# Staging of the last four FFN weight blocks and the order of SP loads at the start of the second phase

A Trainium2 kernel in raw Bass, reviewed for correctness before it was run.

## The reference

~~~python
import numpy as np
import jax
import jax.numpy as jnp
def _softmax(x, axis=-1):
    return jax.nn.softmax(x, axis=axis)
def _gelu(x):
    return jax.nn.gelu(x, approximate=True)
def _silu(x):
    return jax.nn.silu(x)
def _sigmoid(x):
    return jax.nn.sigmoid(x)
def _layernorm(x, axis=-1, eps=1e-05):
    m = jnp.mean(x, axis=axis, keepdims=True)
    v = jnp.var(x, axis=axis, keepdims=True)
    return (x - m) / jnp.sqrt(v + eps)
def _scatter_add(tgt, idx, src, axis=0):
    return tgt.at[idx].add(src)
def _segment_sum(src, seg, n):
    return jax.ops.segment_sum(src, seg, n)
kernel_name = 'mk_flamingo_gated_d1_seqx_r2_763abb'
def setup_inputs(seed: int=0):
    np.random.seed(seed)
    _w = jnp.asarray
    def _rec_inputs():
        import jax
        import jax.numpy as jnp
        _rk = jax.random.key(seed)
        x = -0.0003929 + 0.9999 * jax.random.normal(jax.random.fold_in(_rk, 1), (16, 256, 2048), jnp.float32)
        _lenS = 256 - jax.random.randint(jax.random.fold_in(_rk, 7), (16,), 0, max(1, 256 // 4) + 1, jnp.int32)
        _lenS2 = 256 - jax.random.randint(jax.random.fold_in(_rk, 8), (16,), 0, max(1, 256 // 4) + 1, jnp.int32)
        _ctx_1024P = jax.random.normal(jax.random.fold_in(_rk, 11), (16, 16, 512), jnp.float32)
        _ctx_1024c = jax.random.dirichlet(jax.random.fold_in(_rk, 511), 0.3 * jnp.ones((16,), jnp.float32), (16, 256))
        _ctx_1024t = jnp.einsum('bsk,bkd->bsd', _ctx_1024c, _ctx_1024P)
        _ctx_1024t = _ctx_1024t * jax.lax.rsqrt(jnp.mean(jnp.square(_ctx_1024t)) + 1e-12) * 0.953939
        ctx_1024 = -1.39393e-06 + 0.999914 * (_ctx_1024t + 0.3 * jax.random.normal(jax.random.fold_in(_rk, 611), (16, 256, 512), jnp.float32))
        _g = jax.random.normal(jax.random.fold_in(_rk, 9001), (2, 1), jnp.float32)
        _g = jnp.sign(_g) * jnp.maximum(jnp.abs(_g), 1.0) + (_g == 0) * 1.0
        g_xattn = _g[0]
        g_ffn = _g[1]
        return (x, ctx_1024, g_xattn, g_ffn)
    x, ctx_1024, g_xattn, g_ffn = _rec_inputs()
    def _L0_xattn_setup():
        import jax, jax.numpy as jnp
        import numpy as np
        import math
        DIM_V = 256
        key = jax.random.key(seed)
        k1, k2, k3, k4, k5, k6 = jax.random.split(key, 6)
        B, C, N, M = (8, DIM_V, 2048, 512)
        pcd_up = jax.random.normal(k1, (B, C, N), dtype=jnp.float32)
        pcd_down = jax.random.normal(k2, (B, C, M), dtype=jnp.float32)
        s = 1.0 / math.sqrt(C)
        Wq = jax.random.normal(k3, (C, C), dtype=jnp.float32) * s
        Wk = jax.random.normal(k4, (C, C), dtype=jnp.float32) * s
        Wv = jax.random.normal(k5, (C, C), dtype=jnp.float32) * s
        Wskip = jax.random.normal(k6, (C, C), dtype=jnp.float32) * s
        return {'pcd_up': pcd_up, 'pcd_down': pcd_down, 'Wq': Wq, 'Wk': Wk, 'Wv': Wv, 'Wskip': Wskip}
    _L0_xattn_all = _L0_xattn_setup()
    _L0_xattn_in = {k: v for k, v in _L0_xattn_all.items() if k in ('Wq', 'Wk', 'Wv', 'Wskip')}
    del _L0_xattn_all
    def _L0_ffn_setup():
        import jax, jax.numpy as jnp
        import numpy as np
        B_, S, D_IN, D_OUT = (4, 1024, 2048, 2048)
        N, RANK, ALPHA = (8, 16, 32)
        SCALE = ALPHA / RANK
        key = jax.random.key(seed)
        kx, ka, kb, kw, kbias = jax.random.split(key, 5)
        x = jax.random.normal(kx, (B_, S, D_IN), dtype=jnp.float32)
        lora_A = jax.random.normal(ka, (N, RANK, D_IN), dtype=jnp.float32) * (1.0 / np.sqrt(D_IN))
        lora_B = jax.random.normal(kb, (N, D_OUT, RANK), dtype=jnp.float32) * (1.0 / np.sqrt(RANK))
        W = jax.random.normal(kw, (D_OUT, D_IN), dtype=jnp.float32) * (1.0 / np.sqrt(D_IN))
        bias = jax.random.normal(kbias, (D_OUT,), dtype=jnp.float32) * 0.01
        lora_weights = jnp.full((N,), 1.0 / N, dtype=jnp.float32)
        return {'x': x, 'lora_A': lora_A, 'lora_B': lora_B, 'W': W, 'bias': bias, 'lora_weights': lora_weights}
    _L0_ffn_all = _L0_ffn_setup()
    _L0_ffn_in = {k: v for k, v in _L0_ffn_all.items() if k in ('lora_A', 'lora_B', 'W', 'bias', 'lora_weights')}
    del _L0_ffn_all
    return {'x': x, 'ctx_1024': ctx_1024, 'g_xattn': g_xattn, 'g_ffn': g_ffn, 'L0_xattn_Wq': _L0_xattn_in['Wq'], 'L0_xattn_Wk': _L0_xattn_in['Wk'], 'L0_xattn_Wv': _L0_xattn_in['Wv'], 'L0_xattn_Wskip': _L0_xattn_in['Wskip'], 'L0_ffn_lora_A': _L0_ffn_in['lora_A'], 'L0_ffn_lora_B': _L0_ffn_in['lora_B'], 'L0_ffn_W': _L0_ffn_in['W'], 'L0_ffn_bias': _L0_ffn_in['bias'], 'L0_ffn_lora_weights': _L0_ffn_in['lora_weights']}
def reference(x, ctx_1024, g_xattn, g_ffn, L0_xattn_Wq, L0_xattn_Wk, L0_xattn_Wv, L0_xattn_Wskip, L0_ffn_lora_A, L0_ffn_lora_B, L0_ffn_W, L0_ffn_bias, L0_ffn_lora_weights):
    import jax
    import jax.numpy as jnp
    def _L0_xattn_ref(pcd_up, pcd_down, Wq, Wk, Wv, Wskip):
        import jax, jax.numpy as jnp
        import numpy as np
        import math
        DIM_V = 256
        q = jnp.einsum('oc,bcn->bon', Wq, pcd_up)
        k = jnp.einsum('oc,bcm->bom', Wk, pcd_down)
        v = jnp.einsum('oc,bcm->bom', Wv, pcd_down)
        C = q.shape[1]
        scale = jnp.sqrt(jnp.asarray(C, dtype=q.dtype))
        energy = jnp.einsum('bcn,bcm->bnm', q, k) / scale
        attention = jax.nn.softmax(energy, axis=-1)
        x = jnp.einsum('bnm,bcm->bcn', attention, v)
        skip = jnp.einsum('oc,bcn->bon', Wskip, pcd_up)
        return skip + x
    def _L0_ffn_ref(x, lora_A, lora_B, W, bias, lora_weights):
        import jax, jax.numpy as jnp
        import numpy as np
        B_, S, D_IN, D_OUT = (4, 1024, 2048, 2048)
        N, RANK, ALPHA = (8, 16, 32)
        SCALE = ALPHA / RANK
        h = jnp.einsum('bsd,nrd->nbsr', x, lora_A)
        coef = (SCALE * lora_weights)[:, None, None]
        lora_out = jnp.einsum('nbsr,nor->bso', h, lora_B * coef)
        base = jnp.einsum('bsd,od->bso', x, W) + bias
        return base + lora_out
    x = x + jnp.tanh(g_xattn[0]) * _L0_xattn_ref(_layernorm(x, axis=-1), ctx_1024, L0_xattn_Wq, L0_xattn_Wk, L0_xattn_Wv, L0_xattn_Wskip)
    x = x + jnp.tanh(g_ffn[0]) * _L0_ffn_ref(_layernorm(x, axis=-1), L0_ffn_lora_A, L0_ffn_lora_B, L0_ffn_W, L0_ffn_bias, L0_ffn_lora_weights)
    return x
_drawn_inputs = setup_inputs
def setup_inputs(seed=0):
    import zlib
    import numpy as np
    out = dict(_drawn_inputs(seed))
    spreads = {'L0_ffn_lora_weights': (0.125, 0.2)}
    factors = {'L0_ffn_bias': 8.0}
    for name, (base, spread) in spreads.items():
        noise = np.random.default_rng([zlib.crc32(name.encode()), seed]).standard_normal(out[name].shape)
        drawn = base * np.exp(spread * noise) if base else spread * noise
        out[name] = jnp.asarray(drawn.astype(out[name].dtype))
    for name, factor in factors.items():
        out[name] = (out[name] * factor).astype(out[name].dtype)
    return out
~~~

## The kernel before

This version passed the check below.

Parts that the change does not touch are left out, as marked.

~~~python
from contextlib import ExitStack
import concourse.bass as bass
from concourse import mybir
F32 = mybir.dt.float32
F16 = mybir.dt.float16
U32 = mybir.dt.uint32
ALU = mybir.AluOpType
ACT = mybir.ActivationFunctionType
AX = mybir.AxisListType
RMAX = bass.bass_isa.ReduceOp.max
P = 128
EXPONENT = 0x7F800000
TINY = 1e-30
EPS = 1e-5
U_EXP = 10
P_EXP = 14
IN_EXP = 6
GV_EXP = -7
W_EXP = 14
LORA_SCALE = 2.0
def flamingo_kernel(nc, x, ctx_in, g_xattn, g_ffn, wq, wk, wv, wskip, lora_a, lora_b, w, bias,
                    lora_weights, out):
    B, C, N = x.shape
    M = ctx_in.shape[2]
    NADAPT, RANK, D = lora_a.shape
    O = w.shape[0]
    CT = C // P
    MT = M // P
    CH = 512
    NQ = N // CH
    TPC = CH // P
    TPB = N // P
    KT = D // P
    OC = O // CH
    ST = B * C // P
    XPB = CT * NQ
    assert CT == 2 and MT == 4 and NQ == 4 and TPC == 4 and NADAPT * RANK == P
    x1_dram = nc.dram_tensor("x1_scratch", [B, C, N], F32, kind="Internal").ap()
    x_rows = x.rearrange("b (t p) n -> b p t n", p=P)
    x1_rows = x1_dram.rearrange("b (t p) n -> b p t n", p=P)
    x1_tiles = x1_dram.rearrange("b (t p) n -> (b t) p n", p=P)
    out_tiles = out.rearrange("b (t p) n -> (b t) p n", p=P)
    ctx_rows = ctx_in.rearrange("b (t p) m -> b p t m", p=P)
    with ExitStack() as outer:
        def sem(name):
            return outer.enter_context(nc.semaphore(name))
        def keep(name, shape, dt):
            return outer.enter_context(nc.sbuf_tensor(name, shape, dt))
        ident = keep("ident", [P, P], F32)
        xring = keep("xring", [P, 4, D], F32)
        u2 = keep("u2", [P, D], F32)
        bt = keep("bt", [P, O], F32)
        biasg = keep("biasg", [P, O], F32)
        tg = keep("tg", [P, 2], F32)
        coef = keep("coef", [P, 1], F32)
        wabs = keep("wabs", [P, O * D // (P * 1024)], F32)
        minus_half = keep("minus_half", [P, 2], F32)
        idle_pool = keep("idle_pool", [P, 1], F32)
        idle_dve = keep("idle_dve", [P, 1], F32)
        fscale = keep("fscale", [P, 1], F32)
        a_ffn = keep("a_ffn", [P, 1], F32)
        a_nat = xring[:, 1, :]
        w_stage = [t.rearrange("p (t d) -> p t d", t=4)
                   for t in (xring[:, 2, :], xring[:, 3, :], xring[:, 0, :], u2[:, :])]
        b_nat = u2[:, :].rearrange("p (t n r) -> p t n r", n=NADAPT, r=RANK)
        s_ident0 = sem("s_ident0")
        s_ident = sem("s_ident")
        s_lora_in = sem("s_lora_in")
        s_wstage = [sem(f"s_wstage{i}") for i in range(4)]
        def stage_of(blk):
            return blk % 4 if blk < 12 else blk % 2
        def load_w_block(eng, blk):
            oc, db = blk // 4, blk % 4
            src = w[oc * CH:(oc + 1) * CH, db * 512:(db + 1) * 512].rearrange("(t p) d -> p t d", p=P)
            eng.dma_start(w_stage[stage_of(blk)], src).then_inc(s_wstage[stage_of(blk)], 16)
        with ExitStack() as phase:
            def sb(name, shape, dt):
                return phase.enter_context(nc.sbuf_tensor(name, shape, dt))
            def ps(name):
                return phase.enter_context(nc.psum_tensor(name, [P, CH], F32))
            xb = sb("xb", [P, 2, CT, N], F32)
            uh = sb("uh", [P, CT, N], F16)
            ul = sb("ul", [P, CT, N], F16)
            u32 = sb("u32", [P, CT, CH], F32)
            pf = sb("pf", [P, 4, M], F32)
            pth = sb("pth", [P, 2, MT, CH], F16)
            ptl = sb("ptl", [P, 2, MT, CH], F16)
            ctxr = sb("ctxr", [P, CT, M], F32)
            ctxh = sb("ctxh", [P, CT, M], F16)
            ctxl = sb("ctxl", [P, CT, M], F16)
            gh = sb("gh", [P, 2, CT, M], F16)
            gl = sb("gl", [P, 2, CT, M], F16)
            vh = sb("vh", [P, 2, MT, C], F16)
            vl = sb("vl", [P, 2, MT, C], F16)
            w_nat = sb("w_nat", [P, 4, CT, C], F32)
            wth = sb("wth", [P, 3, CT, C], F16)
            wtl = sb("wtl", [P, 3, CT, C], F16)
            wscan = sb("wscan", [P, 2, 1024], F32)
            wjunk = sb("wjunk", [P, 1024], F32)
            gates = sb("gates", [P, 2], F32)
            wmax = sb("wmax", [P, 3], F32)
            wmaxa = sb("wmaxa", [P, 3], F32)
            wpow = sb("wpow", [P, 3], F32)
            wrec = sb("wrec", [P, 3], F32)
            wscale = sb("wscale", [P, 3], F32)
            c_exp = sb("c_exp", [P, 1], F32)
            c_att = sb("c_att", [P, 1], F32)
            a_skip = sb("a_skip", [P, 1], F32)
            cmax = sb("cmax", [P, 1], F32)
            cmaxa = sb("cmaxa", [P, 1], F32)
            cpow = sb("cpow", [P, 1], F32)
            crec = sb("crec", [P, 1], F32)
            cscale = sb("cscale", [P, 1], F32)
            e_scale = sb("e_scale", [P, 2], F32)
            a_att = sb("a_att", [P, 2], F32)
            fmax = sb("fmax", [P, 3], F32)
            fmaxa = sb("fmaxa", [P, 3], F32)
            fbound = sb("fbound", [P, 2], F32)
            fpow = sb("fpow", [P, 1], F32)
            frec = sb("frec", [P, 1], F32)
            nmax = sb("nmax", [P, 4], F32)
            nbias = sb("nbias", [P, 4], F32)
            rsum = sb("rsum", [P, 4], F32)
            rinv = sb("rinv", [P, 4], F32)
            stats = sb("stats", [P, CT, NQ, 6], F32)
            mv = sb("mv", [P, CT, 2], F32)
            vare = sb("vare", [P, CT], F32)
            rstd = sb("rstd", [P, 2, CT], F32)
            mean = sb("mean", [P, 2, CT], F32)
            ps_e = [ps("ps_e0"), ps("ps_e1")]
            ps_t = [ps("ps_t0"), ps("ps_t1")]
            ps_s = [ps("ps_s0"), ps("ps_s1")]
            ps_a = [ps("ps_a0"), ps("ps_a1")]
            ps_gv = [ps_s[0], ps_a[0], ps_s[1], ps_a[1]]
            ps_wt = [ps_t[0], ps_t[1], ps_e[1]]
            s_w_in = [sem("s_wqk_in"), sem("s_wvskip_in")]
            s_gates_in = sem("s_gates_in")
            s_tanh = sem("s_tanh")
            s_half = sem("s_half")
            s_biasg = sem("s_biasg")
# ... lines 141 to 186 left out
            SCANS = O * D // (P * 1024)
            SPB = SCANS // B
            assert SPB == 2
            w_pieces = w.rearrange("o (h d) -> (o h) d", d=1024).rearrange("(n p) d -> n p d", p=P)
            LAG = 7
            def piece(b, par, s, first):
                if first and s < LAG:
                    return None
                q, rest = divmod(s - LAG if s >= LAG else s - LAG + TPB, 2 * CT)
                return (b, par, q, rest // 2, rest % 2) if s >= LAG else (b - 1, 1 - par, q, rest // 2, rest % 2)
            GV = {9: 0, 10: 1, 11: 2, 12: 3}
            def batches(emit, eng):
# ... lines 199 to 203 left out
            with nc.Block() as block:
                @block.sync
                def _(sp):
# ... lines 207 to 225 left out
                    def load_ffn_weights():
                        sp.dma_start(a_nat, lora_a.rearrange("n r d -> (n r) d")).then_inc(s_lora_in, 16)
                        for n in range(NADAPT):
                            sp.dma_start(coef[n * RANK:(n + 1) * RANK, :],
                                         lora_weights[n:n + 1].rearrange("(a n) -> a n", a=1).to_broadcast([RANK, 1])
                                         ).then_inc(s_lora_in, 16)
                        load_w_block(sp, 0)
                        load_w_block(sp, 1)
                        load_w_block(sp, 2)
                        for n in range(NADAPT):
                            sp.dma_start(b_nat[:, :, n, :], lora_b[n].rearrange("(p t) r -> p t r", p=P)
# ... lines 237 to 304 left out
                def _(act):
# ... lines 306 to 311 left out
                    def gv_high(b, par, k):
                        act.wait_ge(s_gv_ps, 4 * b + k + 1)
                        dst = gh[:, par, k, :] if k < 2 else \
                            vh[:, par, 2 * k - 4:2 * k - 2, :].rearrange("p t c -> p (t c)")
                        nc.scalar.activation(dst, ps_gv[k][:, :], ACT.Copy, scale=2.0 ** GV_EXP).then_inc(s_gvh, 1)
# ... lines 317 to 362 left out
                    def emit(b, par, first, last):
                        for s in range(TPB):
# ... lines 365 to 371 left out
                            if s == 2:
                                u_high(b, 2, None if first else XPB * b - 2)
                            if s == 6:
                                u_high(b, 3, None if first else XPB * b)
                            if not last and s == 5:
                                ctx_high(b + 1)
# ... lines 378 to 381 left out
                            if s in (4, 11):
                                scan(b, 0 if s == 4 else 1, last and s == 11)
                    batches(emit, act)
                    p_normalise(TPB * B - 1, TPB - 1)
# ... lines 386 to 388 left out
                def _(dve):
# ... lines 390 to 444 left out
                    def gv_low(b, par, k):
                        dve.wait_ge(s_gvh, 4 * b + k + 1)
                        dst, hi = (gl[:, par, k, :], gh[:, par, k, :]) if k < 2 else \
                            (vl[:, par, 2 * k - 4:2 * k - 2, :].rearrange("p t c -> p (t c)"),
                             vh[:, par, 2 * k - 4:2 * k - 2, :].rearrange("p t c -> p (t c)"))
# ... lines 450 to 471 left out
                    def add_piece(what):
# ... lines 473 to 475 left out
                        if not is_att:
                            dve.wait_ge(s_skip, n + 1)
                            nc.vector.scalar_tensor_tensor(out=x1, in0=ps_s[ct][:, :], scalar=a_skip[:, 0:1],
                                                           in1=x1, op0=ALU.mult, op1=ALU.add).then_inc(s_skip_add, 1)
                        else:
                            dve.wait_ge(s_att, n + 1)
                            dve.wait_ge(s_skip_add, n + 1)
# ... lines 483 to 527 left out
                    def emit(b, par, first, last):
                        for s in range(TPB):
                            j = TPB * b + s
                            if s - 1 in GV:
                                if last:
                                    bt_quarter(GV[s - 1])
                                else:
                                    gv_low(b + 1, 1 - par, GV[s - 1])
                            row_max(b, par, s)
# ... lines 537 to 594 left out
                    STATS = {3: 0, 6: 1, 9: 2, 11: 3}
# ... lines 596 to 604 left out
                @block.tensor
                def _(pe):
                    def split_product(dst, terms, finish):
                        ops = [(lo_l if k == 2 else hi_l, lo_r if k == 1 else hi_r)
                               for (hi_l, lo_l), (hi_r, lo_r) in terms for k in range(3)]
                        for n, (lhs, rhs) in enumerate(ops):
                            ins = nc.tensor.matmul(dst, lhs, rhs, start=n == 0, stop=n == len(ops) - 1)
                        if finish is not None:
                            ins.then_inc(finish, 1)
                    pe.wait_ge(s_w_in[0], 32)
                    for k in range(CT):
                        for o in range(CT):
                            ins = nc.tensor.matmul(ps_wt[0][:, k * C:(k + 1) * C], w_nat[:, 1, o, k * P:(k + 1) * P],
                                                   w_nat[:, 0, o, :], start=o == 0, stop=o == CT - 1)
                    ins.then_inc(s_wt_ps, 1)
                    pe.wait_ge(s_ident, 1)
                    pe.wait_ge(s_w_in[1], 32)
                    for i in (1, 2):
                        for k in range(CT):
# ... lines 624 to 627 left out
                    def g_or_v(b, par, k):
                        if k == 0:
                            pe.wait_ge(s_ctxl, b + 1)
                        if k < 2:
                            rows = slice(k * P, (k + 1) * P)
                            split_product(ps_gv[k][:, :],
                                          [((wth[:, 0, t, rows], wtl[:, 0, t, rows]), (ctxh[:, t, :], ctxl[:, t, :]))
                                           for t in range(CT)], s_gv_ps)
                        else:
                            for i in range(2):
                                rows = slice((2 * k - 4 + i) * P, (2 * k - 3 + i) * P)
                                split_product(ps_gv[k][:, i * C:(i + 1) * C],
                                              [((ctxh[:, t, rows], ctxl[:, t, rows]), (wth[:, 1, t, :], wtl[:, 1, t, :]))
                                               for t in range(CT)], s_gv_ps if i else None)
                    for k in range(4):
                        if k % 2 == 0:
                            pe.wait_ge(s_wtl, k // 2 + 1)
                        g_or_v(0, 0, k)
                    pe.wait_ge(s_wtl, 3)
                    def energy(b, par, s, first):
                        j = TPB * b + s
                        if s % TPC == 0:
                            pe.wait_ge(s_ul, 8 * b + 2 * (s // TPC) + 2)
                        if s == 0:
                            pe.wait_ge(s_gv, 4 * b + 2)
                        if not (first and s < 2):
                            pe.wait_ge(s_exp, j - 1)
                        split_product(ps_e[s % 2][:, :],
                                      [((uh[:, k, s * P:(s + 1) * P], ul[:, k, s * P:(s + 1) * P]),
                                        (gh[:, par, k, :], gl[:, par, k, :])) for k in range(CT)], s_energy)
                    def transpose_p(j, s):
                        pe.wait_ge(s_pn, j + 1)
                        if not (isinstance(j, int) and j < 2):
                            pe.wait_ge(s_ptl, j - 1)
                        for mt in range(MT):
                            ins = nc.tensor.transpose(ps_t[s % 2][:, mt * P:(mt + 1) * P],
                                                      pf[:, s % 4, mt * P:(mt + 1) * P], ident[:, :])
                        ins.then_inc(s_t, 1)
                    def transpose_lora_b(k):
                        if k == 0:
                            pe.wait_ge(s_lora_in, 16 * (1 + 2 * NADAPT))
                        for t in range(4):
                            ins = nc.tensor.transpose(ps_gv[k][:, t * P:(t + 1) * P],
                                                      b_nat[:, 4 * k + t, :, :].rearrange("p n r -> p (n r)"),
                                                      ident[:, :])
                        ins.then_inc(s_gv_ps, 1)
                    def sum_piece(what, first):
                        b, par, q, ct, is_att = what
                        n = XPB * b + CT * q + ct
                        cols = slice(q * CH, (q + 1) * CH)
                        rows = slice(ct * P, (ct + 1) * P)
                        k = 2 * ct + is_att
                        if q == 0 and first:
                            pe.wait_ge(s_gv, k + 1)
                        elif q == 1:
                            pe.wait_ge(s_gv, 4 * (b + 1) + k + 1)
                        else:
                            pe.wait_ge(s_x1 if is_att else s_skip_add, n - 1)
                        if not is_att:
                            split_product(ps_s[ct][:, :],
                                          [((wth[:, 2, t, rows], wtl[:, 2, t, rows]), (uh[:, t, cols], ul[:, t, cols]))
                                           for t in range(CT)], s_skip)
                            return
                        if ct == 0:
                            pe.wait_ge(s_ptl, TPB * b + TPC * (q + 1))
                            if q == 0:
                                pe.wait_ge(s_gv, 4 * b + 4)
                        split_product(ps_a[ct][:, :],
                                      [((vh[:, par, m, rows], vl[:, par, m, rows]),
                                        (pth[:, q % 2, m, :], ptl[:, q % 2, m, :])) for m in range(MT)], s_att)
                    def emit(b, par, first, last):
                        for s in range(TPB):
                            energy(b, par, s, first)
                            if s in GV:
                                k = GV[s]
                                pe.wait_ge(s_x1 if k % 2 else s_skip_add, XPB * b + k // 2 + 1)
                                if last:
                                    transpose_lora_b(k)
                                else:
                                    g_or_v(b + 1, 1 - par, k)
                            if piece(b, par, s, first):
                                sum_piece(piece(b, par, s, first), first)
                            if not (first and s < 2):
                                transpose_p(TPB * b + s - 2, (s - 2) % TPB)
                    batches(emit, pe)
                    for s in range(LAG):
                        sum_piece(piece(B, B % 2, s, False), False)
                        if s < 2:
                            transpose_p(TPB * B + s - 2, TPB + s - 2)
        with ExitStack() as phase:
            def sb(name, shape, dt):
                return phase.enter_context(nc.sbuf_tensor(name, shape, dt))
            def ps(name):
                return phase.enter_context(nc.psum_tensor(name, [P, CH], F32))
            wh = sb("wh", [P, OC * KT, CH], F16)
            wl = sb("wl", [P, OC * KT, CH], F16)
            u2t = sb("u2t", [P, 2, 2, KT, P], F16)
            stats2 = sb("stats2", [P, 4, 6], F32)
            mv2 = sb("mv2", [P, 2], F32)
            vare2 = sb("vare2", [P, 1], F32)
            rstd2 = sb("rstd2", [P, 1], F32)
            GROUPS = P // 32
            ps_w = [ps(f"ps_w{i}") for i in range(4)]
            ps_f = [ps(f"ps_f{i}") for i in range(OC)]
            def turned(r):
                return u2t[:, r % 2, :, :, :].rearrange("p h t n -> p (h t n)").bitcast(F32)
            s_unit = sem("s_unit")
            s_wh = sem("s_wh")
            s_wl = sem("s_wl")
            s_row_in = [sem(f"s_row_in{i}") for i in range(4)]
            s_out_stored = sem("s_out_stored")
            s_stats2 = sem("s_stats2")
            s_aggr2 = sem("s_aggr2")
            s_vare2 = sem("s_vare2")
            s_rstd2 = sem("s_rstd2")
            s_u2 = sem("s_u2")
            s_xbias = sem("s_xbias")
            s_turned = sem("s_turned")
            s_spread = sem("s_spread")
            s_u2h = sem("s_u2h")
            s_u2l = sem("s_u2l")
            s_f = sem("s_f")
            s_out = sem("s_out")
            def rows_part(k):
                return u2[:, :].rearrange("p (j t n) -> p t j n", j=GROUPS, t=KT)[:, 4 * k:4 * k + 4, :, :]
            def split_part(r, lo, k):
                return u2t[:, r % 2, lo, 4 * k:4 * k + 4, :].rearrange("p t (j n) -> p t j n", j=GROUPS)
            ROWS_AT = {10: 0, 11: 1, 12: 2, 13: 3}
            def row_tiles(emit, eng):
                for r in range(4):
                    emit(r, 0, r, r == 0, False)
                with eng.Fori(1, ST // 4 - 1) as i:
                    for r in range(4):
                        emit(4 * i + r, i, r, False, False)
                for r in range(4):
                    emit(ST - 4 + r, ST // 4 - 1, r, False, r == 3)
            with nc.Block() as block:
                @block.sync
                def _(sp):
                    def load_row(i, r):
                        sp.dma_start(xring[:, r, :], x1_tiles[i, :, :]).then_inc(s_row_in[r], 16)
                    def spread(i, r):
                        sp.wait_ge(s_turned, i + 1)
                        for j in range(GROUPS):
                            for g in range(GROUPS):
                                sp.dma_start(u2[g * 32:(g + 1) * 32, j * CH:(j + 1) * CH],
                                             turned(r)[j * 32:(j + 1) * 32, g * CH:(g + 1) * CH]
                                             ).then_inc(s_spread, 16)
                    load_w_block(sp, 3)
                    for blk in range(4, 16):
                        if blk == 15:
                            spread(0, 0)
                        if blk == 14:
                            sp.wait_ge(s_unit, 4 * 11)
                            load_row(0, 0)
                        sp.wait_ge(s_unit, 4 * (blk - 1 if blk >= 14 else blk - 3))
                        load_w_block(sp, blk)
                    sp.wait_ge(s_unit, OC * KT)
                    load_row(1, 1)
                    load_row(2, 2)
                    def emit(i, f, r, first, last):
                        if not (isinstance(i, int) and i + 3 >= ST):
                            if not first:
                                sp.wait_ge(s_out_stored, 16 * i)
                            load_row(i + 3, (r + 3) % 4)
                        if not last:
                            spread(i + 1, r + 1)
                        if last:
                            for oc in range(OC):
                                sp.wait_ge(s_out, OC * i + oc + 1)
                                sp.dma_start(out_tiles[i, :, oc * CH:(oc + 1) * CH],
                                             xring[:, r, oc * CH:(oc + 1) * CH]).then_inc(s_out_stored, 16)
                        else:
                            sp.wait_ge(s_out, OC * (i + 1))
                            sp.dma_start(out_tiles[i, :, :], xring[:, r, :]).then_inc(s_out_stored, 16)
                    row_tiles(emit, sp)
                    sp.wait_ge(s_out_stored, 16 * (ST - 1 + OC))
                @block.gpsimd
                def _(pool):
                    def prepare(i, r):
                        pool.wait_ge(s_vare2, i + 1)
                        nc.gpsimd.tensor_tensor(rstd2[:, :], vare2[:, :], minus_half[:, 0:1],
                                                ALU.pow).then_inc(s_rstd2, 1)
                        pool.wait_ge(s_u2, i + 1)
                        nc.gpsimd.tensor_tensor(xring[:, r, :], xring[:, r, :], biasg[:, :],
                                                ALU.add).then_inc(s_xbias, 1)
                    def emit(i, f, r, first, last):
                        if not last:
                            prepare(i + 1, (r + 1) % 4)
                    prepare(0, 0)
                    row_tiles(emit, pool)
                @block.scalar
                def _(act):
                    def w_high(oc, kt):
                        act.wait_ge(s_unit, KT * oc + kt + 1)
                        nc.scalar.activation(wh[:, bass.ds(KT * oc + kt, 1), :], ps_w[kt % 4][:, None, :],
                                             ACT.Copy, scale=fscale[:, 0:1]).then_inc(s_wh, 1)
                    def u2_high(i, r, ks):
                        for k in ks:
                            if k == 0:
                                act.wait_ge(s_spread, 16 * GROUPS * GROUPS * (i + 1))
                            nc.scalar.activation(split_part(r, 0, k), rows_part(k), ACT.Copy).then_inc(s_u2h, 1)
                    def emit(i, f, r, first, last):
                        if not last:
                            u2_high(i + 1, r + 1, range(4))
                    with act.Fori(0, OC - 1) as oc:
                        for kt in range(KT):
                            w_high(oc, kt)
                    for kt in range(KT):
                        w_high(OC - 1, kt)
                        if kt in ROWS_AT:
                            u2_high(0, 0, [ROWS_AT[kt]])
                    row_tiles(emit, act)
                @block.vector
                def _(dve):
                    def row_stats(i, f, r, qs):
                        if qs[0] == 0:
                            dve.wait_ge(s_row_in[r], 16 * (f + 1))
                        for q in qs:
                            nc.vector.bn_stats(stats2[:, q, :], xring[:, r, q * CH:(q + 1) * CH]).then_inc(s_stats2, 1)
                    def row_aggregate(i):
                        dve.wait_ge(s_stats2, 4 * (i + 1))
                        nc.vector.tensor_copy(idle_dve[:, :], minus_half[:, 0:1])
                        nc.vector.bn_aggr(mv2[:, :], stats2[:, :, :].rearrange("p q s -> p (q s)")).then_inc(s_aggr2, 1)
                        dve.wait_ge(s_aggr2, i + 1)
                        nc.vector.tensor_scalar(vare2[:, :], mv2[:, 1:2], EPS, 2.0 ** (-2 * U_EXP),
                                                ALU.add, ALU.mult).then_inc(s_vare2, 1)
                    def row_normalise(i, r):
                        dve.wait_ge(s_rstd2, i + 1)
                        if isinstance(i, int) and i == 0:
                            dve.wait_ge(s_unit, KT * (OC - 1))
                        else:
                            dve.wait_ge(s_u2l, 4 * i)
                        nc.vector.tensor_scalar(
                            u2[:, :].rearrange("p (g t a) -> p t g a", g=GROUPS, t=KT),
                            xring[:, r, :].rearrange("p (t g a) -> p t g a", g=GROUPS, t=KT),
                            mv2[:, 0:1], rstd2[:, 0:1], ALU.subtract, ALU.mult).then_inc(s_u2, 1)
                        dve.wait_ge(s_u2, i + 1)
                        if not (isinstance(i, int) and i < 2):
                            dve.wait_ge(s_f, OC * (i - 1))
                        nc.vector.transpose(turned(r), u2[:, :]).then_inc(s_turned, 1)
                    def u2_low(i, r, ks):
                        for k in ks:
                            dve.wait_ge(s_u2h, 4 * i + k + 1)
                            nc.vector.tensor_tensor(split_part(r, 1, k), rows_part(k), split_part(r, 0, k),
                                                    ALU.subtract).then_inc(s_u2l, 1)
                    def finish(i, r, oc):
                        dve.wait_ge(s_f, OC * i + oc + 1)
                        if oc == 0:
                            dve.wait_ge(s_xbias, i + 1)
                        o = xring[:, r, oc * CH:(oc + 1) * CH]
                        nc.vector.scalar_tensor_tensor(out=o, in0=ps_f[oc][:, :], scalar=a_ffn[:, 0:1], in1=o,
                                                       op0=ALU.mult, op1=ALU.add).then_inc(s_out, 1)
                    def w_low(oc, kt):
                        dve.wait_ge(s_wh, KT * oc + kt + 1)
                        n = bass.ds(KT * oc + kt, 1)
                        nc.vector.scalar_tensor_tensor(
                            out=wl[:, n, :], in0=ps_w[kt % 4][:, None, :], scalar=fscale[:, 0:1],
                            in1=wh[:, n, :], op0=ALU.mult, op1=ALU.subtract).then_inc(s_wl, 1)
                    with dve.Fori(0, OC - 1) as oc:
                        for kt in range(KT):
                            w_low(oc, kt)
                    for kt in range(KT):
                        w_low(OC - 1, kt)
                        if kt < 2:
                            row_stats(0, 0, 0, (2 * kt, 2 * kt + 1))
                        if kt == 2:
                            row_aggregate(0)
                        if kt == 3:
                            row_normalise(0, 0)
                        if kt in ROWS_AT:
                            u2_low(0, 0, [ROWS_AT[kt]])
                    def emit(i, f, r, first, last):
                        if not last:
                            row_stats(i + 1, f + (1 if r == 3 else 0), (r + 1) % 4, range(4))
                            row_aggregate(i + 1)
                            row_normalise(i + 1, (r + 1) % 4)
                        finish(i, r, 0)
                        if not last:
                            u2_low(i + 1, r + 1, (0, 1))
                        finish(i, r, 1)
                        if not last:
                            u2_low(i + 1, r + 1, (2, 3))
                        finish(i, r, 2)
                        finish(i, r, 3)
                    row_tiles(emit, dve)
                @block.tensor
                def _(pe):
                    def unit(oc, kt):
                        stage = stage_of(4 * (OC - 1) + kt // 4) if isinstance(oc, int) and oc == OC - 1 else kt // 4
                        if kt % 4 == 0:
                            if isinstance(oc, int) and oc == OC - 1:
                                pe.wait_ge(s_wstage[stage], 16 * (OC + kt // 8))
                            else:
                                pe.wait_ge(s_wstage[stage], 16 * (oc + 1))
                        if not (isinstance(oc, int) and oc == 0 and kt < 4):
                            pe.wait_ge(s_wl, KT * oc + kt - 3)
                        for t in range(4):
                            nc.tensor.matmul(ps_w[kt % 4][:, t * P:(t + 1) * P],
                                             w_stage[stage][:, t, (kt % 4) * P:(kt % 4 + 1) * P],
                                             ident[:, :], is_transpose=True, start=t == 0, stop=False)
                        nc.tensor.matmul(ps_w[kt % 4][:, :], a_nat[:, kt * P:(kt + 1) * P],
                                         bt[:, bass.ds(CH * oc, CH)], start=False, stop=True).then_inc(s_unit, 1)
                    for kt in range(KT):
                        unit(0, kt)
                    with pe.Fori(1, OC - 1) as oc:
                        for kt in range(KT):
                            unit(oc, kt)
                    def product(i, r, oc):
                        if oc == 0:
                            pe.wait_ge(s_u2l, 4 * (i + 1))
                        if isinstance(i, int) and i == 0:
                            pe.wait_ge(s_wl, KT * (oc + 1))
                        if not (isinstance(i, int) and i == 0):
                            pe.wait_ge(s_out, OC * (i - 1) + oc + 1)
                        for kt in range(KT):
                            hi, lo = u2t[:, r % 2, 0, kt, :], u2t[:, r % 2, 1, kt, :]
                            n = oc * KT + kt
                            nc.tensor.matmul(ps_f[oc][:, :], hi, wh[:, n, :], start=kt == 0, stop=False)
                            nc.tensor.matmul(ps_f[oc][:, :], hi, wl[:, n, :], start=False, stop=False)
                            ins = nc.tensor.matmul(ps_f[oc][:, :], lo, wh[:, n, :], start=False,
                                                   stop=kt == KT - 1)
                        ins.then_inc(s_f, 1)
                    for kt in range(KT):
                        unit(OC - 1, kt)
                    def emit(i, f, r, first, last):
                        for oc in range(OC):
                            product(i, r, oc)
                    row_tiles(emit, pe)
_INS = ["x", "ctx_1024", "g_xattn", "g_ffn", "L0_xattn_Wq", "L0_xattn_Wk", "L0_xattn_Wv", "L0_xattn_Wskip",
        "L0_ffn_lora_A", "L0_ffn_lora_B", "L0_ffn_W", "L0_ffn_bias", "L0_ffn_lora_weights"]
def kernel(**inputs):
    import numpy as _np
    import concourse.bacc as _bacc
    from concourse import mybir as _mybir
    from concourse.bass_utils import run_bass_kernel_spmd as _run
    nc = _bacc.Bacc("TRN2", target_bir_lowering=False, num_devices=1)
    arrays, args = {}, []
    for name in _INS:
        a = _np.ascontiguousarray(inputs[name])
        arrays[f"in_{name}"] = a
        args.append(nc.dram_tensor(f"in_{name}", a.shape, _mybir.dt.from_np(a.dtype), kind="ExternalInput").ap())
    args.append(nc.dram_tensor("out_0", inputs["x"].shape, _mybir.dt.float32, kind="ExternalOutput").ap())
    flamingo_kernel(nc, *args)
    r = _run(nc, [arrays], core_ids=[0])
    return r.results[0]["out_0"]
~~~

## The change

The change gives the last column group of FFN weights a fifth staging buffer, taken from the half of `u2t` that stays idle until row 1. Block 14 is loaded there as soon as the second phase begins, so it no longer waits for stage 0 to be drained. Block 15 then takes stage 0 as soon as block 12 has been transposed, one block earlier than before. `spread(0, 0)` follows that load, so a wait for the first turned row can no longer hold up the last weight block.

~~~diff
--- before.py
+++ after.py
@@ -65,11 +65,11 @@
         b_nat = u2[:, :].rearrange("p (t n r) -> p t n r", n=NADAPT, r=RANK)
         s_ident0 = sem("s_ident0")
         s_ident = sem("s_ident")
         s_lora_in = sem("s_lora_in")
-        s_wstage = [sem(f"s_wstage{i}") for i in range(4)]
+        s_wstage = [sem(f"s_wstage{i}") for i in range(5)]
         def stage_of(blk):
-            return blk % 4 if blk < 12 else blk % 2
+            return blk % 4 if blk < 12 else (0, 1, 4, 0)[blk - 12]
         def load_w_block(eng, blk):
             oc, db = blk // 4, blk % 4
             src = w[oc * CH:(oc + 1) * CH, db * 512:(db + 1) * 512].rearrange("(t p) d -> p t d", p=P)
             eng.dma_start(w_stage[stage_of(blk)], src).then_inc(s_wstage[stage_of(blk)], 16)
@@ -728,8 +728,10 @@
             rstd2 = sb("rstd2", [P, 1], F32)
             GROUPS = P // 32
             ps_w = [ps(f"ps_w{i}") for i in range(4)]
             ps_f = [ps(f"ps_f{i}") for i in range(OC)]
+            w_stage.append(u2t[:, 1, :, :, :].rearrange("p h t n -> p (h t n)").bitcast(F32)
+                           .rearrange("p (t d) -> p t d", t=4))
             def turned(r):
                 return u2t[:, r % 2, :, :, :].rearrange("p h t n -> p (h t n)").bitcast(F32)
             s_unit = sem("s_unit")
             s_wh = sem("s_wh")
@@ -773,16 +775,17 @@
                                 sp.dma_start(u2[g * 32:(g + 1) * 32, j * CH:(j + 1) * CH],
                                              turned(r)[j * 32:(j + 1) * 32, g * CH:(g + 1) * CH]
                                              ).then_inc(s_spread, 16)
                     load_w_block(sp, 3)
-                    for blk in range(4, 16):
-                        if blk == 15:
-                            spread(0, 0)
-                        if blk == 14:
-                            sp.wait_ge(s_unit, 4 * 11)
-                            load_row(0, 0)
-                        sp.wait_ge(s_unit, 4 * (blk - 1 if blk >= 14 else blk - 3))
+                    load_w_block(sp, 14)
+                    for blk in range(4, 14):
+                        sp.wait_ge(s_unit, 4 * (blk - 3))
                         load_w_block(sp, blk)
+                    sp.wait_ge(s_unit, 4 * 11)
+                    load_row(0, 0)
+                    sp.wait_ge(s_unit, 4 * 13)
+                    load_w_block(sp, 15)
+                    spread(0, 0)
                     sp.wait_ge(s_unit, OC * KT)
                     load_row(1, 1)
                     load_row(2, 2)
                     def emit(i, f, r, first, last):
@@ -916,9 +919,9 @@
                     def unit(oc, kt):
                         stage = stage_of(4 * (OC - 1) + kt // 4) if isinstance(oc, int) and oc == OC - 1 else kt // 4
                         if kt % 4 == 0:
                             if isinstance(oc, int) and oc == OC - 1:
-                                pe.wait_ge(s_wstage[stage], 16 * (OC + kt // 8))
+                                pe.wait_ge(s_wstage[stage], 16 * {12: 4, 13: 4, 14: 1, 15: 5}[12 + kt // 4])
                             else:
                                 pe.wait_ge(s_wstage[stage], 16 * (oc + 1))
                         if not (isinstance(oc, int) and oc == 0 and kt < 4):
                             pe.wait_ge(s_wl, KT * oc + kt - 3)
~~~

## The check

The check is the build for the chip, then a run in the instruction-level simulator with its race detector on. The run must end, and the outputs must be finite and agree with the reference within bounds. The ways it can end:

A. it passes
B. a data race: two accesses to the same memory (SBUF, PSUM or DRAM) that nothing orders, a PSUM bank conflict among them
C. a semaphore race: a wait that different increments can meet, or an increment or clear that is not ordered with a wait and can change what the wait sees
D. deadlock or hang: instructions wait on each other for ever, whether the build finds the cycle, the simulator stops, or the run times out
E. NaN or inf turns up in an output or on the way
F. wrong values: finite, but they differ from the reference by more than the check allows
G. a read of memory that was never written or still holds another tile's data, or an access out of bounds
H. the build refuses the kernel: no space, an operand or instruction that the hardware rules do not allow, or a check of the builder such as low-precision accumulation
I. the chip stops the program with an error

## The review, before the run

**The new stage, `u2t[:, 1]`.** This is the place that deserves the least trust, because the buffer has a later owner. One half of `u2t` is 2·16·128 F16 values, or 8192 bytes. As F32 that is [4, 512] per partition, exactly one block, and `turned(r)` already uses the same bitcast. SP writes it with `load_w_block(sp, 14)`. PE reads it in units (3, 8..11), which raise `s_unit` to 57..60.

The next writer is DVE, with `nc.vector.transpose(turned(r), u2[:, :])` for row 1. The `s_f` wait is skipped there because `i < 2`, so order must come from elsewhere. Row 1 is normalised in `emit` for row 0, after the whole `w_low(OC - 1, kt)` loop. The last `w_low` waits for `s_wh` 64, and ACT's last `w_high` waits for `s_unit` 64. PE's reads of stage 4 are therefore finished before DVE writes. PE had itself waited for `s_wstage[4]`, so the DMA's write is ordered as well. Row 0 uses half 0 only. ACT, DVE and SP touch half 1 again only after row 1's transpose.

**Start of the phase.** The load of block 14 has no wait. The existing load of block 3 into `u2`, which held `b_nat`, already stands behind the boundary between the two Blocks with no wait of its own. By size, `wh` and `wl` take 131072 bytes ahead of `u2t`, while the first phase's buffers come to about 129.5 thousand bytes. With stack allocation the new stage does not even overlap them.

**Stage 0, `xring[:, 2]`.** Blocks 0, 4, 8, 12 and 15 give five increments of 16. Block 15 is issued after `sp.wait_ge(s_unit, 4 * 13)`, and block 12's units end at `s_unit` 52. PE waits for 64 at block 12 and 80 at block 15. The fifth load cannot help meet the fourth wait, because it is issued only after PE has passed that wait. `load_row(2, 2)` follows `s_unit` 64, when block 15 has been read.

**Stage 1, `xring[:, 3]`.** Blocks 1, 5, 9 and 13 give 64, and the table asks for 4. `load_row(3, 3)` comes after `s_unit` 64. Safe.

**Stages 2 and 3.** Block 10 ends at `s_unit` 44, which is the wait before `load_row(0, 0)`. Block 11 ends at 48, which is the wait before DVE writes `u2` for row 0. Unchanged and safe.

**Blocks 4 to 13.** Each waits for `4 * (blk - 3)`, the last unit of block `blk - 4`, which held the same stage. Blocks 12 and 13 map to stages 0 and 1, so the rule holds for them too.

**Index agreement.** `stage_of(12 + kt // 4)` gives 0, 1, 4, 0, and the wait table gives 4, 4, 1, 5 for the same blocks. Loader and reader use the same function. `w_stage.append` runs before any call that indexes entry 4.

**Deadlock.**
- SP waits for 44, loads row 0, waits for 52, loads block 15, then waits in `spread` for `s_turned` 1.
- Units up to 52 need `s_wl` of at most 48 and block 12, so they need nothing from row 0.
- DVE needs row 0 from kt 0, and it is already issued.
- `s_turned` comes at kt 3 and needs Pool's `s_rstd2` and `s_unit` 48.
- ACT's `u2_high` at kt 10 needs the spread, which depends on no later unit.
- PE at kt 12 needs block 15, issued before the spread. No cycle.

**DMA overlap in `spread(0, 0)`.** It reads half 0 of `u2t` and writes `u2`. Block 15 goes to `xring[:, 2]`, so the two are disjoint.

**Space and rules.** SBUF use does not grow, and one semaphore is added. The transposes still take F32 in and write F32 out. PSUM groups and numerics are untouched, and the same W values reach the same units.

The omitted lines could matter only if the first phase used the stage semaphores or ended with DMAs unwaited. Apart from the printed loads of blocks 0 to 2, the earlier version already depended on neither being so.

A 92%, B 3%, C 1%, D 1.5%, E 0.3%, F 1%, G 0.5%, H 0.5%, I 0.2%

Forecast: A

## The result

The version passed the check.

## Which parts matter

Each of these was run through the same check:

- the change without its part at lines 69 to 71 (from `s_wstage = [sem(f"s_wstage{i}") for i in range(4)]`) of the kernel before: failed with a data race ("RaceCondition: Single-core race (core 0) / WRITE(xring) without proper synchronization with prior op READ(xring) which is PE instruction #5469, but this WRITE is only synchronized with PE instructions through #5468. The current op is SDMA packets on HWDGE queue of SP (qSPDynamicHW) engines 0,1,2,3,4,5,6,7,8,9,10,11,12,13,14,15 (#236 on engine 0). / Prior Instruction I-5755 :  PE Matmult wait:S[s_wstage0]>=16 out=[dt.float32@ps_w0_set:[[512, 128], [1, 128]]] in=[dt.float32@ident_set:[[128, 128], [1, 128]], dt.float32@xring_set+4096:[[8192, 128], [1, 128]]")
- the change without its part at lines 777 to 785 (from `for blk in range(4, 16):`) of the kernel before: passed the check
- the change without its part at lines 920 to 920 (from `pe.wait_ge(s_wstage[stage], 16 * (OC + kt // 8))`) of the kernel before: deadlocked ("DeadlockException: Deadlock detected! / simulate(): machine quiescent with 37 timeline(s) still parked — deadlock: /   core 0 I-4387: parked on SemWait { wait: SyncWait { sync_type: semaphore, id: 171, ant_name: Some("s_unit"), wait_mode: sem_ge_imm, wait_value: Some(64), wait_reg: None }, receive_overhead_ns: 0 }")

## Why

**The new buffer and its later owner.** `w_stage.append(u2t[:, 1, ...])` lends row 1's half of `u2t` to block 14. Per partition that half is 2·16·128 F16 values, 8192 bytes, which is exactly [4, 512] in F32.

PE reads it in units kt 8 to 11 of the last column group, which raise `s_unit` to 57..60. The next writer is DVE's `nc.vector.transpose(turned(r), u2[:, :])` for row 1. The direct `s_f` wait is skipped there because `i < 2`.

The order comes from a chain instead. Row 1 is normalised only in `emit` for row 0, after the whole `w_low(OC - 1, kt)` loop. The last `w_low` waits for `s_wh` 64, and ACT's last `w_high` waits for `s_unit` 64. A second tie gives the same order: row 1's `row_normalise` waits for `s_u2l` 4, and the fourth `u2_low` of row 0 follows `w_low` at kt 13, which waits for `s_wh` 62.

**Why block 14 may load without a wait.** The load needs no wait because nothing in the second phase uses stage 4 before it, and by size no buffer of the first phase overlaps it. The run without the part at lines 69 to 71 shows the opposite case. There `stage_of(14)` is 14 % 2 = 0, while `load_w_block(sp, 14)` is still issued with no wait. The detector reported a WRITE of `xring` against a PE read waiting on `S[s_wstage0]>=16` at `xring_set+4096`. That offset is `xring[:, 2]`, which is stage 0. The text does not name the block, but the other later loads into stage 0 in that run, blocks 4, 8 and 12 and `load_row(2, 2)`, all follow `s_unit` waits, so the early load of block 14 fits.

**Counts of increments against waits.** Stage 0 takes blocks 0, 4, 8, 12 and 15, so 80. Stage 1 takes four blocks, so 64. Stage 4 takes one, so 16. The table `{12: 4, 13: 4, 14: 1, 15: 5}` asks for 64, 64, 16 and 80.

The run without that line kept `16 * (OC + kt // 8)`, which asks 80 of stage 4 at kt 8.
- In SP's code order, the only load into stage 4 stands near the start. It is followed by blocks 4 to 13, `load_row(0, 0)`, block 15 and `spread(0, 0)`, and then `sp.wait_ge(s_unit, OC * KT)`.
- In PE's code order, the stage wait stands before the four units of block 14, so `s_unit` stops at 56.
- PE waits for increments that no later line makes, and SP waits for PE at 64. The reported parked wait is `s_unit` with value 64.

**The fifth load of stage 0.** Block 15 overwrites block 12 after `sp.wait_ge(s_unit, 4 * 13)`, and block 12's units end at 52. A wait of `4 * 12` would let the DMA overwrite data PE still reads (not run). With the wait at 52, PE has passed its wait for 64 before the load is issued, so the fifth load cannot help meet the fourth wait. This matters because the Trainium skill's DMA page says two DMAs in flight on one semaphore can fill a wait early.

**The reordered SP code.** The run without the part at lines 777 to 785 passed. There block 14 goes to stage 4 after `s_unit` 52, and block 15 goes to stage 0 after the spread and 56. Both are later than needed and still safe. The new order therefore serves timing, not correctness. Putting block 15 before `spread(0, 0)` makes no cycle: the wait for 52 ahead of it needs nothing from the spread, and the spread needs `s_turned` 1, which DVE reaches at kt 3 of the last group.

**Not settled.** No run removed the `append` by itself. With `stage_of` returning 4 and a list of four entries, the kernel should fail in Python while it is being built (not run). No run isolates the reuse of `u2t[:, 1]`; only the clean passes of the race detector cover it. No timing is shown, so any gain is unproven.

## On a chip

The pass covers ordering and values in the simulator; nothing shown is a run on a chip, and no duration is given for either version. The Trainium skill's DMA page says only the full 16 means that a transfer has landed, and by the code each stage wait asks for its block's full count while no later load of that stage is in flight, so the reuse of the stages does not rest on DMA timing.

## The review in hindsight

The review was right, and the deciding step was following `u2t[:, 1]` to its next writer. It saw that the `s_f` wait is skipped for `i < 2` and asked what else orders the write. It found the answer in "The last `w_low` waits for `s_wh` 64, and ACT's last `w_high` waits for `s_unit` 64."

Its counts agree with two of the later runs. "Blocks 0, 4, 8, 12 and 15 give five increments of 16" and the table check are the arithmetic that the old wait line fails, where stage 4 is asked for 80. The run without lines 69 to 71 also loses the agreement between `stage_of` and the table, though the failure reported there fits the unguarded load into stage 0.

One point it did not draw out is that the rest of the change does not need the SP reordering. With the old loop, the new stage map and the new waits still match, and that run passed. The review treated the new SP order as a deadlock risk and cleared it, but did not say that the new map and the new counts are also correct under the old order. The new order does need the new map, as the run without lines 69 to 71 shows.

## What to carry to other kernels

When a block moves to another buffer, check three things together: the map from block to buffer, the expected semaphore count of every buffer whose loads change, and the condition under which the load may be issued. Here leaving out the map gave a data race, and leaving out the new counts gave a deadlock. For a borrowed buffer, find the next owner's first write and name the chain of waits back to the last read, above all where a direct wait is skipped for the first trips. A load without a wait is safe into a buffer that no earlier read or write can still be using, provided that no earlier write of its source can still be in flight and its increment cannot help meet another load's wait.
